# A change to a kernel

A Trainium2 kernel in raw Bass. Each change is traced through the code before it is run; then its result is given, and at the end why.

## The inputs

From the reference program:

~~~python
kernel_name = 'mk_xattn_seq_d1_seqx_r2_ba63a2'
_drawn_inputs = setup_inputs
def setup_inputs(seed: int=0):
    np.random.seed(seed)
    _w = jnp.asarray
    def _rec_inputs():
        import jax
        import jax.numpy as jnp
        _rk = jax.random.key(seed)
        x = -0.0003929 + 0.9999 * jax.random.normal(jax.random.fold_in(_rk, 1), (16, 512, 512), jnp.float32)
        _lenS = 512 - jax.random.randint(jax.random.fold_in(_rk, 7), (16,), 0, max(1, 512 // 4) + 1, jnp.int32)
        _lenS2 = 77 - jax.random.randint(jax.random.fold_in(_rk, 8), (16,), 0, max(1, 77 // 4) + 1, jnp.int32)
        _ctx_1024P = jax.random.normal(jax.random.fold_in(_rk, 11), (16, 16, 512), jnp.float32)
        _ctx_1024c = jax.random.dirichlet(jax.random.fold_in(_rk, 511), 0.3 * jnp.ones((16,), jnp.float32), (16, 77))
        _ctx_1024t = jnp.einsum('bsk,bkd->bsd', _ctx_1024c, _ctx_1024P)
        _ctx_1024t = _ctx_1024t * jax.lax.rsqrt(jnp.mean(jnp.square(_ctx_1024t)) + 1e-12) * 0.953939
        ctx_1024 = 2.81802e-05 + 1.00001 * (_ctx_1024t + 0.3 * jax.random.normal(jax.random.fold_in(_rk, 611), (16, 77, 512), jnp.float32))
        _validS = jnp.arange(512)[None, :] < _lenS[:, None]
        _validS2 = jnp.arange(77)[None, :] < _lenS2[:, None]
        _causal = jnp.tril(jnp.ones((512, 512), dtype=bool))
        mask_BxS_ff1 = jnp.where(jnp.ones((16, 512), dtype=bool), 1.0, 0.0).astype(jnp.float32)
        return (x, ctx_1024, mask_BxS_ff1)
    x, ctx_1024, mask_BxS_ff1 = _rec_inputs()
    def _L0_xattn_setup():
        import jax, jax.numpy as jnp
        import numpy as np
        B, L, D = (8, 1024, 512)
        key = jax.random.key(seed)
        ks = jax.random.split(key, 12)
        s = 1.0 / np.sqrt(D)
        return {'q': jax.random.normal(ks[0], (B, L, D), jnp.float32), 'k': jax.random.normal(ks[1], (B, L, D), jnp.float32), 'v': jax.random.normal(ks[2], (B, L, D), jnp.float32), 'mask': jnp.ones((B, L), jnp.float32), 'Wq': jax.random.normal(ks[3], (D, D), jnp.float32) * s, 'bq': jnp.zeros((D,), jnp.float32), 'Wk': jax.random.normal(ks[4], (D, D), jnp.float32) * s, 'bk': jnp.zeros((D,), jnp.float32), 'Wv': jax.random.normal(ks[5], (D, D), jnp.float32) * s, 'bv': jnp.zeros((D,), jnp.float32), 'Wg': jax.random.normal(ks[6], (2 * D, D), jnp.float32) * (1.0 / np.sqrt(2 * D)), 'bg': jnp.zeros((D,), jnp.float32)}
    _L0_xattn_all = _L0_xattn_setup()
    _L0_xattn_in = {k: v for k, v in _L0_xattn_all.items() if k in ('Wq', 'bq', 'Wk', 'bk', 'Wv', 'bv', 'Wg', 'bg')}
    del _L0_xattn_all
    return {'x': x, 'ctx_1024': ctx_1024, 'mask_BxS_ff1': mask_BxS_ff1, 'L0_xattn_Wq': _L0_xattn_in['Wq'], 'L0_xattn_bq': _L0_xattn_in['bq'], 'L0_xattn_Wk': _L0_xattn_in['Wk'], 'L0_xattn_bk': _L0_xattn_in['bk'], 'L0_xattn_Wv': _L0_xattn_in['Wv'], 'L0_xattn_bv': _L0_xattn_in['bv'], 'L0_xattn_Wg': _L0_xattn_in['Wg'], 'L0_xattn_bg': _L0_xattn_in['bg']}
def setup_inputs(seed=0):
    import zlib
    import numpy as np
    out = dict(_drawn_inputs(seed))
    spreads = {'L0_xattn_bq': (0.0, 0.551),
     'L0_xattn_bk': (0.0, 0.8),
     'L0_xattn_bv': (0.0, 0.1),
     'L0_xattn_bg': (0.0, 0.654)}
    factors = {}
    for name, (base, spread) in spreads.items():
        noise = np.random.default_rng([zlib.crc32(name.encode()), seed]).standard_normal(out[name].shape)
        drawn = base * np.exp(spread * noise) if base else spread * noise
        out[name] = jnp.asarray(drawn.astype(out[name].dtype))
    for name, factor in factors.items():
        out[name] = (out[name] * factor).astype(out[name].dtype)
    return out
~~~

## The kernel

This version passes the check below.

~~~python
from contextlib import ExitStack
import concourse.bass as bass
import concourse.mybir as mybir
from concourse.alu_op_type import AluOpType as ALU
F32 = mybir.dt.float32
F32R = mybir.dt.float32r
ACT = mybir.ActivationFunctionType
AX = mybir.AxisListType
P = 128
B, L, D = 16, 512, 512
S = 77
SP = S + 1
C = D // P
T = L // P
HI, LO = 0, 1
SCALE = float(D) ** -0.5
NT = B * T
KEYS = B * SP
KT = -(-KEYS // P)
KROWS = [min(P, KEYS - k * P) for k in range(KT)]
MB = 3
MCOLS = KEYS // MB
LO_A = 45
LO_B = S - LO_A
K_A, K_B = S + LO_A, S + LO_B
SB_ORDER = [12, 13, 14, 15] + list(range(12))
PRODUCTS = [(HI, HI), (HI, LO), (LO, HI)]
JOBS = [("g", c) for c in range(C)] + [("wqg", c) for c in range(C)]
JOBS += [("mt", m * C + c) for m in range(MB) for c in range(C)]
for _k in range(KT + 1):
    JOBS += [("vT", _k - 1)] if _k else []
    JOBS += [("v", _k)] if _k < KT else []
    JOBS += [("vg", _k - 1)] if _k else []
J = {s: n for n, s in enumerate(JOBS)}
NJ = len(JOBS)
def bank_of(n):
    return n if n < 2 * C else (n - NJ) % 5
def before_in_bank(n):
    return max([m for m in range(n) if bank_of(m) == bank_of(n)], default=-1) + 1
def last_in_bank(i):
    return max(m for m in range(NJ) if bank_of(m) == i) + 1
BASE = 16640
A0 = 0
B0 = 3 * 4096
C0 = B0 + 4096
D0 = C0 + 4096
E0 = D0 + 2 * C * KEYS
F0 = E0 + 4096
V0 = F0 + 4096
G0 = V0 + 4096
H0 = G0 + 3 * 2048
def build(nc, io):
    with ExitStack() as es:
        es.enter_context(nc.sbuf_tensor("slab", [P, 53120], F32))
        def sb(name, at, shape, dt=F32):
            return nc.alloc_sbuf_tensor_at(name, shape, dt, offset=BASE + 4 * at)
        def sem(name):
            return es.enter_context(nc.semaphore(name))
        bank = [es.enter_context(nc.psum_tensor(f"bank{i}", [P, 512], F32)) for i in range(8)]
        gate_ps, attn_ps, sT_ps, score_ps, turn_ps = bank[0:3], bank[3:5], bank[5], bank[6], bank[7]
        u_dram = nc.dram_tensor("u_dram", [2, D], F32, kind="Internal").ap()
        v_dram = nc.dram_tensor("v_dram", [KEYS, 2, 2 * D], F32, kind="Internal").ap()
        wkT = sb("wkT", A0, [P, 2, C, D], F32R)
        wqT = sb("wqT", A0 + 4096, [P, 2, C, D], F32R)
        wg1 = sb("wg1", A0 + 8192, [P, 2, C, D], F32R)
        mt = sb("mt", A0, [P, 2, C, KEYS], F32R)
        vT = [sb(f"vT{i}", A0 + 2 * C * KEYS + i * 1024, [P, 2, C, P], F32R) for i in range(2)]
        g_s = sb("g_s", B0, [P, 2, C, D], F32R)
        wg2 = sb("wg2", B0, [P, 2, C, D], F32R)
        wqg = sb("wqg", C0, [P, 2, C, D], F32R)
        ctxT = sb("ctxT", D0, [P, 2, C, KEYS], F32R)
        zeros = sb("zeros", D0, [P, D], mybir.dt.bfloat16)
        v_ext = [sb(f"v_ext{i}", D0 + i * 2048, [P, 2, 2 * D], F32R) for i in range(2)]
        wT = sb("wT", D0 + 4096, [P, 2, L], F32R)
        sT = sb("sT", D0 + 5120, [S, L])
        shifted = sb("shifted", D0 + 5632, [P, T, S])
        expd = sb("expd", D0 + 5952, [P, T, S])
        w_a = sb("w_a", D0 + 6272, [P, T, K_A])
        w_b = sb("w_b", D0 + 6784, [P, T, K_B])
        wv = sb("wv", E0, [P, 2, C, D], F32R)
        xT = [sb("xT0", F0, [P, 2, C, L], F32R), sb("xT1", E0, [P, 2, C, L], F32R)]
        ctxT_raw = sb("ctxT_raw", F0, [P, C, KEYS])
        wg1T_raw = sb("wg1T_raw", F0, [P, C, D])
        wg2_raw = sb("wg2_raw", F0 + 2048, [P, C, D])
        v_st = [sb(f"v_st{i}", V0 + i * 2048, [P, 2, 2 * D], F32R) for i in range(2)]
        out_sb = sb("out_sb", V0, [P, T, D])
        tanh_sb = sb("tanh_sb", V0 + 2048, [P, 2, D])
        prod_sb = sb("prod_sb", V0 + 3072, [P, 2, D])
        wqT_raw, wkT_raw, wg1_raw = (sb(n, G0 + i * 2048, [P, C, D]) for i, n in enumerate(("wqT_raw", "wkT_raw", "wg1_raw")))
        wq_rows, wv_raw, wk_rows = (sb(n, G0 + i * 2048, [P, C, D]) for i, n in enumerate(("wq_rows", "wv_raw", "wk_rows")))
        ctx_rows = [sb(f"ctx_rows{i}", G0 + i * 2048, [S, 4, D]) for i in range(3)] + [sb("ctx_rows3", F0, [S, 4, D])]
        x_raw = sb("x_raw", G0, [P, C, L])
        x_rows = [sb(f"x_rows{i}", G0 + (i + 1) * 2048, [P, T, D]) for i in range(2)]
        v_f = sb("v_f", H0, [P, D])
        bq_row = sb("bq_row", H0, [P, D])
        vg_f = sb("vg_f", H0 + 512, [P, D])
        bk_row = sb("bk_row", H0 + 512, [P, D])
        btot_pc = sb("btot_pc", H0 + 512, [P, D])
        bv_row = sb("bv_row", H0 + 1024, [P, D])
        btot_row = sb("btot_row", H0 + 1536, [P, D])
        u_row = sb("u_row", H0 + 2048, [P, D])
        dot_tmp = sb("dot_tmp", H0 + 2560, [P, D])
        ident = sb("ident", H0 + 3072, [P, P])
        mask_c = sb("mask_c", H0 + 3200, [P, NT])
        half_mask = sb("half_mask", H0 + 3264, [P, NT])
        sb_c = sb("sb_c", H0 + 3328, [S, B])
        sb_dot = sb("sb_dot", H0 + 3344, [S, B])
        wqbk_c = sb("wqbk_c", H0 + 3360, [P, C])
        u_c = sb("u_c", H0 + 3368, [P, C])
        gb_c = sb("gb_c", H0 + 3376, [P, C])
        bg_c = sb("bg_c", H0 + 3384, [P, C])
        btot_c = sb("btot_c", H0 + 3392, [P, C])
        bqbk = sb("bqbk", H0 + 3400, [P, 1])
        rowmax = sb("rowmax", H0 + 3408, [P, T])
        rowsum = sb("rowsum", H0 + 3416, [P, T])
        rinv = sb("rinv", H0 + 3424, [P, T])
        prob = shifted
        qk_in = [sem(f"qk_in{c}") for c in range(C)]
        wg1_in, ctxT_in = ([sem(f"{w}_in{c}") for c in range(C)] for w in ("wg1", "ctxT"))
        wq_rows_in, wk_rows_in, wg1T_in, wv_in, wg2_in = (sem(n) for n in ("wq_rows_in", "wk_rows_in", "wg1T_in", "wv_in", "wg2_in"))
        ctx_in = [sem(f"ctx_in{i}") for i in range(4)]
        brow_in, bv_in, bg_in, mask_in = sem("brow_in"), sem("bv_in"), sem("bg_in"), sem("mask_in")
        u_out, u_in, gb_out, gb_in = sem("u_out"), sem("u_in"), sem("gb_out"), sem("gb_in")
        v_stored, vg_stored = ([sem(f"{v}_stored{i}") for i in range(2)] for v in ("v", "vg"))
        vext_in = [sem(f"vext_in{i}") for i in range(2)]
        xT_in = [sem(f"xT_in{c}") for c in range(C)]
        x_in = [[sem(f"x_in{i}{t}") for t in range(T)] for i in range(2)]
        stored = [sem(f"stored{t}") for t in range(T)]
        zeros_made = sem("zeros_made")
        ident_zeroed, ident_made, half_made = sem("ident_zeroed"), sem("ident_made"), sem("half_made")
        qk_hi, qk_lo, wg1_hi, wg1_lo = sem("qk_hi"), sem("qk_lo"), sem("wg1_hi"), sem("wg1_lo")
        ctxT_hi, ctxT_lo = sem("ctxT_hi"), sem("ctxT_lo")
        wv_hi, wv_lo, wg2_hi, wg2_lo = sem("wv_hi"), sem("wv_lo"), sem("wg2_hi"), sem("wg2_lo")
        job_done, job_hi, job_drained = sem("job_done"), sem("job_hi"), sem("job_drained")
        v_hi, v_lo, vg_hi, vg_lo = sem("v_hi"), sem("v_lo"), sem("vg_hi"), sem("vg_lo")
        dots_made, btot_made, btot_turned, sb_made = sem("dots_made"), sem("btot_made"), sem("btot_turned"), sem("sb_made")
        xT_hi, xT_lo = sem("xT_hi"), sem("xT_lo")
        sT_done, sT_made, scores_done = sem("sT_done"), sem("sT_made"), sem("scores_done")
        max_made, shift_made, exp_made = sem("max_made"), sem("shift_made"), sem("exp_made")
        sum_made, rinv_made, prob_made = sem("sum_made"), sem("rinv_made"), sem("prob_made")
        prob_hi, prob_split = sem("prob_hi"), sem("prob_split")
        stacked_a, stacked_b = sem("stacked_a"), sem("stacked_b")
        wa_turned, wb_turned, wTa_made, wTb_made = sem("wa_turned"), sem("wb_turned"), sem("wTa_made"), sem("wTb_made")
        gate_done, attn_done = sem("gate_done"), sem("attn_done")
        tanh_made, prod_made, out_made = sem("tanh_made"), sem("prod_made"), sem("out_made")
        DOT = {n: i for i, n in enumerate(
            [("bqbk", 0)] + [("wqbk", c) for c in range(C)] + [("u", c) for c in range(C)]
            + [("gb", c) for c in range(C)] + [("sb", b) for b in SB_ORDER])}
        HALVED = {s: n + 1 for n, s in enumerate(s for s in JOBS if s[0] in ("g", "wqg", "mt", "vT"))}
        x_v = io["x"].rearrange("b (t p) d -> b t p d", p=P)
        out_v = io["out"].rearrange("b (t p) d -> b t p d", p=P)
        def f32(ap):
            return ap.bitcast(F32)
        def row(ap):
            return ap.rearrange("(a n) -> a n", a=1).broadcast_to([P, D])
        def mcols(m):
            return slice((m // C) * MCOLS, (m // C + 1) * MCOLS)
        block = es.enter_context(nc.Block())
        @block.sync
        def _(sync):
            for c in range(C):
                sync.dma_start(wqT_raw[:, c], io["wqT"][:, c]).then_inc(qk_in[c], 16)
            for c in range(C):
                sync.dma_start(wg1_raw[:, c], io["wg1"][:, c]).then_inc(wg1_in[c], 16)
            for c in range(C):
                sync.dma_start(ctxT_raw[:, c], io["ctxT"][:, c]).then_inc(ctxT_in[c], 16)
            sync.dma_start(bk_row[:, :], row(io["bk"])).then_inc(brow_in, 16)
            sync.dma_start(bq_row[:, :], row(io["bq"])).then_inc(brow_in, 16)
            sync.wait_ge(qk_hi, 2 * C)
            sync.wait_ge(qk_lo, 2 * C)
            sync.dma_start(wq_rows[:, :, :], io["wq"]).then_inc(wq_rows_in, 16)
            sync.dma_start(wv_raw[:, :, :], io["wv"]).then_inc(wv_in, 16)
            sync.dma_start(bv_row[:, :], row(io["bv"])).then_inc(bv_in, 16)
            sync.dma_start(bg_c[:, :], io["bg"]).then_inc(bg_in, 16)
            sync.dma_start(mask_c[:, :], io["mask"]).then_inc(mask_in, 16)
            sync.wait_ge(wg1_hi, C)
            sync.wait_ge(wg1_lo, C)
            sync.dma_start(wk_rows[:, :, :], io["wk"]).then_inc(wk_rows_in, 16)
            sync.wait_ge(ctxT_hi, C)
            sync.wait_ge(ctxT_lo, C)
            sync.dma_start(wg2_raw[:, :, :], io["wg2"]).then_inc(wg2_in, 16)
            sync.dma_start(wg1T_raw[:, :, :], io["wg1T"]).then_inc(wg1T_in, 16)
            def load_ctx(i):
                sync.dma_start(ctx_rows[i][:, :, :], io["ctx"][i * 4:(i + 1) * 4].rearrange("b k d -> k b d")).then_inc(ctx_in[i], 16)
            sync.wait_ge(dots_made, DOT["wqbk", C - 1] + 1)
            load_ctx(0)
            sync.wait_ge(wv_hi, C)
            sync.wait_ge(wv_lo, C)
            load_ctx(1)
            sync.wait_ge(dots_made, DOT["u", C - 1] + 1)
            sync.dma_start(u_dram[0].rearrange("(p c) -> p c", p=P), u_c[:, :]).then_inc(u_out, 16)
            load_ctx(2)
            sync.wait_ge(u_out, 16)
            sync.dma_start(u_row[:, :], row(u_dram[0])).then_inc(u_in, 16)
            sync.wait_ge(btot_made, 1)
            sync.dma_start(u_dram[1].rearrange("(p c) -> p c", p=P), btot_c[:, :]).then_inc(gb_out, 16)
            load_ctx(3)
            sync.wait_ge(gb_out, 16)
            sync.dma_start(btot_pc[:, :], row(u_dram[1])).then_inc(gb_in, 16)
            def load_rows(b, t):
                sync.dma_start(x_rows[b % 2][:, t, :], x_v[b, t]).then_inc(x_in[b % 2][t], 16)
            def load_xT(b, chunks=range(C)):
                for c in chunks:
                    sync.dma_start(x_raw[:, c], io["xT"][b, :, c]).then_inc(xT_in[c], 16)
            def store_v(k):
                i, n = k % 2, KROWS[k]
                sync.wait_ge(v_lo, k + 1)
                sync.dma_start(v_dram[k * P:k * P + n, :, 0:D], f32(v_st[i][0:n, :, 0:D])).then_inc(v_stored[i], 16)
            def store_vg(k):
                i, n = k % 2, KROWS[k]
                sync.wait_ge(vg_lo, k + 1)
                sync.dma_start(v_dram[k * P:k * P + n, :, D:2 * D], f32(v_st[i][0:n, :, D:2 * D])).then_inc(vg_stored[i], 16)
            def load_vext(b):
                i, r = b % 2, b * SP
                sync.dma_start(f32(v_ext[i][0:S, 0, :]), v_dram[r:r + S, HI, :]).then_inc(vext_in[i], 16)
                sync.dma_start(f32(v_ext[i][0:S, 1, :]), v_dram[r:r + S, HI, :]).then_inc(vext_in[i], 16)
                sync.dma_start(f32(v_ext[i][S:K_A, 0, :]), v_dram[r:r + LO_A, LO, :]).then_inc(vext_in[i], 16)
                sync.dma_start(f32(v_ext[i][S:K_B, 1, :]), v_dram[r + LO_A:r + S, LO, :]).then_inc(vext_in[i], 16)
            def wait_stored(tiles):
                for i in range(2):
                    sync.wait_ge(v_stored[i], 16 * ((tiles + 1 - i) // 2))
                    sync.wait_ge(vg_stored[i], 16 * ((tiles + 1 - i) // 2))
            for k in range(KT):
                store_v(k)
                if k >= 1:
                    store_vg(k - 1)
                if k == 5:
                    sync.wait_ge(dots_made, DOT["sb", 3] + 1)
                    load_xT(0, (0, 1))
                if k == 6:
                    load_xT(0, (2, 3))
                if k == 7:
                    sync.wait_ge(dots_made, DOT["sb", 7] + 1)
                    load_rows(0, 0)
                    load_rows(0, 1)
                if k == 8:
                    load_rows(0, 2)
                    load_rows(0, 3)
            sync.wait_ge(xT_lo, C)
            load_xT(1)
            sync.wait_ge(job_done, J["v", KT - 1] + 1)
            wait_stored(2)
            load_vext(0)
            load_vext(1)
            store_vg(KT - 1)
            sync.wait_ge(dots_made, DOT["sb", 11] + 1)
            for t in range(T):
                load_rows(1, t)
            wait_stored(KT)
            for b in range(B):
                if 1 <= b < B - 1:
                    sync.wait_ge(attn_done, b * T)
                    load_vext(b + 1)
                if b + 2 < B:
                    sync.wait_ge(xT_lo, (b + 2) * C)
                    load_xT(b + 2)
                for t in range(T):
                    sync.wait_ge(out_made, b * T + t + 1)
                    sync.dma_start(out_v[b, t], out_sb[:, t, :]).then_inc(stored[t], 16)
                    if b + 2 < B:
                        load_rows(b + 2, t)
            for t in range(T):
                sync.wait_ge(stored[t], 16 * B)
        @block.tensor
        def _(pe):
            def products(ps, lhs, rhs, chunks=range(C)):
                for c in chunks:
                    for n, (s, m) in enumerate(PRODUCTS):
                        last = pe.matmul(ps, lhs(s, c), rhs(m, c), start=(c == 0 and n == 0), stop=(c == C - 1 and n == 2))
                return last
            def bank_free(n):
                if before_in_bank(n):
                    pe.wait_ge(job_drained, before_in_bank(n))
            def ps_of(step):
                bank_free(J[step])
                return bank[bank_of(J[step])]
            pe.wait_ge(zeros_made, 1)
            for _ in range(12):
                pe.matmul(turn_ps[:, :], zeros[:, 0:P], zeros[:, :], start=True, stop=True)
            for c in range(C):
                pe.wait_ge(qk_lo, 2 * c + 2)
                for cc in range(C):
                    last = products(bank[bank_of(J["g", cc])][:, :], lambda s, c: wkT[:, s, c, cc * P:(cc + 1) * P],
                                    lambda s, c: wqT[:, s, c, :], (c,))
                    if c == C - 1:
                        last.then_inc(job_done, 1)
            for k in range(C):
                ps = ps_of(("wqg", k))
                for c in range(C):
                    if k == 0:
                        pe.wait_ge(wg1_lo, c + 1)
                    last = products(ps[:, :], lambda s, c: wqT[:, s, c, k * P:(k + 1) * P], lambda s, c: wg1[:, s, c, :], (c,))
                last.then_inc(job_done, 1)
            pe.wait_ge(ctxT_lo, C)
            for m in range(MB * C):
                k = m % C
                ps = ps_of(("mt", m))
                if m == 0:
                    pe.wait_ge(job_drained, J["g", C - 1] + 1)
                products(ps[:, 0:MCOLS], lambda s, c: g_s[:, s, c, k * P:(k + 1) * P],
                         lambda s, c: ctxT[:, s, c, mcols(m)]).then_inc(job_done, 1)
            def turn_v(k):
                n = KROWS[k]
                ps = ps_of(("vT", k))
                pe.wait_ge(job_drained, J["v", k] + 1)
                for c in range(C):
                    last = pe.transpose(ps[:, c * P:c * P + n], v_f[0:n, c * P:(c + 1) * P], ident[0:n, 0:n])
                last.then_inc(job_done, 1)
            def scores_T(b):
                pe.wait_ge(xT_lo, b * C + C)
                if b == 0:
                    pe.wait_ge(job_drained, max(last_in_bank(5), J["mt", MB * C - 1] + 1))
                else:
                    pe.wait_ge(sT_made, b)
                products(sT_ps[0:S, :], lambda s, c: mt[:, s, c, b * SP:b * SP + S], lambda s, c: xT[b % 2][:, s, c, :]).then_inc(sT_done, 1)
            def turn_scores(b):
                pe.wait_ge(sT_made, b + 1)
                if b == 0:
                    pe.wait_ge(job_drained, last_in_bank(6))
                else:
                    pe.wait_ge(wTb_made, b)
                for t in range(T):
                    last = pe.transpose(score_ps[:, t * S:(t + 1) * S], sT[:, t * P:(t + 1) * P], ident[0:S, 0:S])
                last.then_inc(scores_done, 1)
            for k in range(KT + 1):
                if k >= 1:
                    turn_v(k - 1)
                if k < KT:
                    n = KROWS[k]
                    ps = ps_of(("v", k))
                    if k == 0:
                        pe.wait_ge(wv_lo, C)
                    products(ps[0:n, :], lambda s, c: ctxT[:, s, c, k * P:k * P + n], lambda s, c: wv[:, s, c, :]).then_inc(job_done, 1)
                else:
                    scores_T(0)
                if k >= 1:
                    n = KROWS[k - 1]
                    ps = ps_of(("vg", k - 1))
                    if k == 1:
                        pe.wait_ge(wg2_lo, C)
                    pe.wait_ge(job_drained, J["vT", k - 1] + 1)
                    products(ps[0:n, :], lambda s, c: vT[(k - 1) % 2][:, s, c, 0:n], lambda s, c: wg2[:, s, c, :]).then_inc(job_done, 1)
            def gate_main(b, t, chunks=range(C)):
                n, q = b * T + t, slice(t * P, (t + 1) * P)
                if chunks[0] == 0:
                    if n >= 3:
                        pe.wait_ge(tanh_made, n - 2)
                    else:
                        pe.wait_ge(job_drained, last_in_bank(n))
                for c in chunks:
                    for s, m in PRODUCTS:
                        pe.matmul(gate_ps[n % 3][:, :], xT[b % 2][:, s, c, q], wqg[:, m, c, :],
                                  start=(c == 0 and (s, m) == PRODUCTS[0]), stop=False)
            def turn_probs(b):
                pe.wait_ge(prob_split, b + 1)
                pe.wait_ge(stacked_a, b + 1)
                pe.wait_ge(stacked_b, b + 1)
                if b == 0:
                    pe.wait_ge(job_drained, last_in_bank(7))
                for t in range(T):
                    last = pe.transpose(turn_ps[0:K_A, t * P:(t + 1) * P], w_a[:, t, :], ident[:, :])
                last.then_inc(wa_turned, 1)
                for t in range(T):
                    last = pe.transpose(score_ps[0:K_B, t * P:(t + 1) * P], w_b[:, t, :], ident[:, :])
                last.then_inc(wb_turned, 1)
            def attend(b, t):
                n, q, v = b * T + t, slice(t * P, (t + 1) * P), v_ext[b % 2]
                if t == 0:
                    pe.wait_ge(wTa_made, b + 1)
                    pe.wait_ge(wTb_made, b + 1)
                    pe.wait_ge(vext_in[b % 2], 64 * (b // 2 + 1))
                ps = gate_ps[n % 3]
                pe.matmul(ps[:, :], wT[0:K_A, 0, q], v[0:K_A, 0, D:2 * D], start=False, stop=False)
                pe.matmul(ps[:, :], wT[0:K_B, 1, q], v[0:K_B, 1, D:2 * D], start=False, stop=True).then_inc(gate_done, 1)
                if n >= 2:
                    pe.wait_ge(prod_made, n - 1)
                else:
                    pe.wait_ge(job_drained, last_in_bank(3 + n))
                ps = attn_ps[n % 2]
                pe.matmul(ps[:, :], wT[0:K_A, 0, q], v[0:K_A, 0, 0:D], start=True, stop=False)
                pe.matmul(ps[:, :], wT[0:K_B, 1, q], v[0:K_B, 1, 0:D], start=False, stop=True).then_inc(attn_done, 1)
            turn_scores(0)
            for b in range(B):
                more = b + 1 < B
                gate_main(b, 0)
                gate_main(b, 1, range(0, C // 2))
                turn_probs(b)
                gate_main(b, 1, range(C // 2, C))
                attend(b, 0)
                gate_main(b, 2)
                attend(b, 1)
                if more:
                    scores_T(b + 1)
                attend(b, 2)
                gate_main(b, 3, range(0, C // 2))
                if more:
                    turn_scores(b + 1)
                gate_main(b, 3, range(C // 2, C))
                attend(b, 3)
        @block.scalar
        def _(act):
            def hi(dst, src, made):
                act.activation(dst, src, ACT.Copy).then_inc(made, 1)
            def job_hi_of(step, dst, src):
                act.wait_ge(job_done, J[step] + 1)
                act.activation(dst, src, ACT.Copy).then_inc(job_hi, 1)
            def xT_hi_of(b):
                for c in range(C):
                    act.wait_ge(xT_in[c], 16 * (b + 1))
                    act.activation(xT[b % 2][:, HI, c], x_raw[:, c], ACT.Copy).then_inc(xT_hi, 1)
            for c in range(C):
                act.dma_start(wkT_raw[:, c], io["wkT"][:, c]).then_inc(qk_in[c], 16)
            for c in range(C):
                act.wait_ge(qk_in[c], 32)
                hi(wqT[:, HI, c], wqT_raw[:, c], qk_hi)
                hi(wkT[:, HI, c], wkT_raw[:, c], qk_hi)
            for c in range(C):
                act.wait_ge(wg1_in[c], 16)
                hi(wg1[:, HI, c], wg1_raw[:, c], wg1_hi)
            for c in range(C):
                job_hi_of(("g", c), g_s[:, HI, c], bank[bank_of(J["g", c])][:, :])
            for c in range(C):
                act.wait_ge(ctxT_in[c], 16)
                hi(ctxT[:, HI, c], ctxT_raw[:, c], ctxT_hi)
                job_hi_of(("wqg", c), wqg[:, HI, c], bank[bank_of(J["wqg", c])][:, :])
            act.wait_ge(dots_made, DOT["wqbk", C - 1] + 1)
            for m in range(MB * C):
                k = m % C
                act.wait_ge(job_done, J["mt", m] + 1)
                act.activation(mt[:, HI, k, mcols(m)], bank[bank_of(J["mt", m])][:, 0:MCOLS], ACT.Identity,
                               bias=wqbk_c[:, k:k + 1]).then_inc(job_hi, 1)
                if m == 2:
                    act.wait_ge(wv_in, 16)
                    for c in range(C):
                        hi(wv[:, HI, c], wv_raw[:, c], wv_hi)
            act.wait_ge(wg2_in, 16)
            act.wait_ge(job_done, J["mt", MB * C - 1] + 1)
            for c in range(C):
                hi(wg2[:, HI, c], wg2_raw[:, c], wg2_hi)
            for k in range(KT + 1):
                if k >= 1:
                    n = KROWS[k - 1]
                    ps = bank[bank_of(J["vT", k - 1])][:, :].rearrange("p (c k) -> p c k", c=C)
                    job_hi_of(("vT", k - 1), vT[(k - 1) % 2][:, HI, :, 0:n], ps[:, :, 0:n])
                if k < KT:
                    n = KROWS[k]
                    act.wait_ge(job_drained, J["v", k] + 1)
                    if k >= 2:
                        act.wait_ge(v_stored[k % 2], 16 * (k // 2))
                    hi(v_st[k % 2][0:n, HI, 0:D], v_f[0:n, :], v_hi)
                if k == 7:
                    act.wait_ge(dots_made, DOT["sb", 15] + 1)
                    act.wait_ge(wg2_lo, C)
                    xT_hi_of(0)
                if k >= 1:
                    n = KROWS[k - 1]
                    act.wait_ge(job_drained, J["vg", k - 1] + 1)
                    if k - 1 >= 2:
                        act.wait_ge(vg_stored[(k - 1) % 2], 16 * ((k - 1) // 2))
                    hi(v_st[(k - 1) % 2][0:n, HI, D:2 * D], vg_f[0:n, :], vg_hi)
            def exps(b):
                act.wait_ge(shift_made, b + 1)
                act.activation(expd[:, :, :], shifted[:, :, :], ACT.Exp, scale=SCALE).then_inc(exp_made, 1)
            def stack_probs(b):
                act.wait_ge(prob_hi, b + 1)
                act.activation(w_a[:, :, S:K_A], w_a[:, :, 0:LO_A], ACT.Copy).then_inc(stacked_a, 1)
                act.activation(w_b[:, :, S:K_B], w_a[:, :, LO_A:S], ACT.Copy).then_inc(stacked_b, 1)
            def tanh_tile(b, t):
                n = b * T + t
                act.wait_ge(gate_done, n + 1)
                if n >= 2:
                    act.wait_ge(prod_made, n - 1)
                if n < 2:
                    for i in range(2):
                        act.wait_ge(v_stored[i], 16 * ((KT + 1 - i) // 2))
                        act.wait_ge(vg_stored[i], 16 * ((KT + 1 - i) // 2))
                act.activation(tanh_sb[:, n % 2, :], gate_ps[n % 3][:, :], ACT.Tanh, scale=0.5).then_inc(tanh_made, 1)
            exps(0)
            for b in range(B):
                more = b + 1 < B
                stack_probs(b)
                if more:
                    xT_hi_of(b + 1)
                act.wait_ge(wa_turned, b + 1)
                act.activation(wT[0:K_A, 0, :], turn_ps[0:K_A, :], ACT.Copy).then_inc(wTa_made, 1)
                act.wait_ge(wb_turned, b + 1)
                act.activation(wT[0:K_B, 1, :], score_ps[0:K_B, :], ACT.Copy).then_inc(wTb_made, 1)
                tanh_tile(b, 0)
                tanh_tile(b, 1)
                tanh_tile(b, 2)
                if more:
                    exps(b + 1)
                tanh_tile(b, 3)
        @block.vector
        def _(dve):
            def lo(dst, src, hi_, sem_, value, made):
                dve.wait_ge(sem_, value)
                dve.tensor_tensor(dst, src, f32(hi_), ALU.subtract).then_inc(made, 1)
            def job_lo_of(step, dst, src, hi_):
                dve.wait_ge(job_hi, HALVED[step])
                dve.tensor_tensor(dst, src, f32(hi_), ALU.subtract).then_inc(job_drained, 1)
            def dot(name, rows, row_, col):
                if DOT[name]:
                    dve.wait_ge(dots_made, DOT[name])
                dve.tensor_tensor_reduce(dot_tmp[0:rows.shape[0], :], rows, row_, 1.0, 0.0, ALU.mult, ALU.add, col).then_inc(dots_made, 1)
            def ctx_dot(b):
                if b == SB_ORDER[0]:
                    dve.wait_ge(u_in, 16)
                dve.wait_ge(ctx_in[b // 4], 16)
                dot(("sb", b), ctx_rows[b // 4][:, b % 4, :], u_row[0:S, :], sb_dot[:, b:b + 1])
            def add_sb(b):
                dve.wait_ge(sT_done, b + 1)
                dve.tensor_scalar(sT[:, :], sT_ps[0:S, :], sb_c[:, b:b + 1], None, ALU.add).then_inc(sT_made, 1)
            dve.memset(zeros[:, :], 0.0).then_inc(zeros_made, 1)
            for c in range(C):
                lo(wqT[:, LO, c], wqT_raw[:, c], wqT[:, HI, c], qk_hi, 2 * c + 1, qk_lo)
                lo(wkT[:, LO, c], wkT_raw[:, c], wkT[:, HI, c], qk_hi, 2 * c + 2, qk_lo)
            for c in range(C):
                lo(wg1[:, LO, c], wg1_raw[:, c], wg1[:, HI, c], wg1_hi, c + 1, wg1_lo)
            for c in range(C):
                job_lo_of(("g", c), g_s[:, LO, c], bank[bank_of(J["g", c])][:, :], g_s[:, HI, c])
            for c in range(C):
                lo(ctxT[:, LO, c], ctxT_raw[:, c], ctxT[:, HI, c], ctxT_hi, c + 1, ctxT_lo)
                job_lo_of(("wqg", c), wqg[:, LO, c], bank[bank_of(J["wqg", c])][:, :], wqg[:, HI, c])
            dve.wait_ge(brow_in, 32)
            dot(("bqbk", 0), bq_row[:, :], bk_row[:, :], bqbk[:, 0:1])
            dve.wait_ge(wq_rows_in, 16)
            for c in range(C):
                dot(("wqbk", c), wq_rows[:, c], bk_row[:, :], wqbk_c[:, c:c + 1])
            dve.wait_ge(dots_made, DOT["wqbk", C - 1] + 1)
            for m in range(MB * C):
                k = m % C
                dve.wait_ge(job_hi, HALVED["mt", m])
                dve.scalar_tensor_tensor(mt[:, LO, k, mcols(m)], bank[bank_of(J["mt", m])][:, 0:MCOLS], wqbk_c[:, k:k + 1],
                                         f32(mt[:, HI, k, mcols(m)]), ALU.add, ALU.subtract).then_inc(job_drained, 1)
                if m in (2, 3, 4, 5):
                    c = m - 2
                    if c == 0:
                        dve.wait_ge(wk_rows_in, 16)
                    dot(("u", c), wk_rows[:, c], bq_row[:, :], u_c[:, c:c + 1])
                if m in (6, 7, 8, 9):
                    c = m - 6
                    if c == 0:
                        dve.wait_ge(wg1T_in, 16)
                        dve.wait_ge(bg_in, 16)
                    dot(("gb", c), wg1T_raw[:, c], bq_row[:, :], gb_c[:, c:c + 1])
                if m == 10:
                    dve.wait_ge(dots_made, DOT["gb", C - 1] + 1)
                    dve.tensor_tensor(btot_c[:, :], gb_c[:, :], bg_c[:, :], ALU.add).then_inc(btot_made, 1)
                    dve.wait_ge(mask_in, 16)
                    dve.tensor_scalar(half_mask[:, :], mask_c[:, :], 0.5, None, ALU.mult).then_inc(half_made, 1)
            for k in range(KT + 1):
                if k >= 1:
                    n = KROWS[k - 1]
                    ps = bank[bank_of(J["vT", k - 1])][:, :].rearrange("p (c k) -> p c k", c=C)
                    job_lo_of(("vT", k - 1), vT[(k - 1) % 2][:, LO, :, 0:n], ps[:, :, 0:n], vT[(k - 1) % 2][:, HI, :, 0:n])
                if 1 <= k <= B // 2:
                    ctx_dot(SB_ORDER[2 * k - 2])
                if k < KT:
                    n = KROWS[k]
                    if k == 0:
                        dve.wait_ge(bv_in, 16)
                        dve.wait_ge(dots_made, DOT["gb", C - 1] + 1)
                    else:
                        dve.wait_ge(v_hi, k)
                        dve.wait_ge(v_lo, k)
                    dve.wait_ge(job_done, J["v", k] + 1)
                    dve.tensor_tensor(v_f[0:n, :], bank[bank_of(J["v", k])][0:n, :], bv_row[0:n, :], ALU.add).then_inc(job_drained, 1)
                if 1 <= k <= B // 2:
                    ctx_dot(SB_ORDER[2 * k - 1])
                if k == KT:
                    add_sb(0)
                if k >= 1:
                    n = KROWS[k - 1]
                    if k == 1:
                        dve.wait_ge(gb_in, 16)
                        dve.tensor_copy(btot_row[:, :].rearrange("p (c k) -> p c k", c=C),
                                        btot_pc[:, :].rearrange("p (k c) -> p c k", c=C)).then_inc(btot_turned, 1)
                        dve.wait_ge(btot_turned, 1)
                    else:
                        dve.wait_ge(vg_hi, k - 1)
                        dve.wait_ge(vg_lo, k - 1)
                    dve.wait_ge(job_done, J["vg", k - 1] + 1)
                    dve.tensor_tensor(vg_f[0:n, :], bank[bank_of(J["vg", k - 1])][0:n, :], btot_row[0:n, :], ALU.add).then_inc(job_drained, 1)
                if k == KT - 1:
                    dve.wait_ge(dots_made, DOT["sb", SB_ORDER[-1]] + 1)
                    dve.tensor_scalar(sb_c[:, :], sb_dot[:, :], bqbk[0:S, 0:1], None, ALU.add).then_inc(sb_made, 1)
                    dve.wait_ge(sb_made, 1)
            def softmax_max(b):
                sc = score_ps[:, 0:T * S].rearrange("p (t k) -> p t k", t=T)
                dve.wait_ge(scores_done, b + 1)
                dve.tensor_reduce(rowmax[:, :], sc, AX.X, ALU.max).then_inc(max_made, 1)
                dve.wait_ge(max_made, b + 1)
                dve.tensor_tensor(shifted[:, :, :], sc, rowmax[:, :].unsqueeze(2).broadcast_to([P, T, S]), ALU.subtract).then_inc(shift_made, 1)
            def softmax_rest(b):
                dve.wait_ge(exp_made, b + 1)
                dve.tensor_reduce(rowsum[:, :], expd[:, :, :], AX.X, ALU.add).then_inc(sum_made, 1)
                dve.wait_ge(sum_made, b + 1)
                dve.reciprocal(rinv[:, :], rowsum[:, :]).then_inc(rinv_made, 1)
                dve.wait_ge(rinv_made, b + 1)
                dve.tensor_tensor(prob[:, :, :], expd[:, :, :], rinv[:, :].unsqueeze(2).broadcast_to([P, T, S]), ALU.mult).then_inc(prob_made, 1)
                dve.wait_ge(prob_made, b + 1)
                dve.tensor_copy(w_a[:, :, 0:S].bitcast(F32R), prob[:, :, :]).then_inc(prob_hi, 1)
                dve.wait_ge(prob_hi, b + 1)
                dve.tensor_tensor(w_b[:, :, 0:S].bitcast(F32R), prob[:, :, :], w_a[:, :, 0:S], ALU.subtract).then_inc(prob_split, 1)
            def product(b, t):
                n = b * T + t
                dve.wait_ge(tanh_made, n + 1)
                dve.wait_ge(attn_done, n + 1)
                if n >= 2:
                    dve.wait_ge(out_made, n - 1)
                dve.scalar_tensor_tensor(prod_sb[:, n % 2, :], tanh_sb[:, n % 2, :], 1.0, attn_ps[n % 2][:, :],
                                         ALU.add, ALU.mult).then_inc(prod_made, 1)
            def output(b, t):
                n = b * T + t
                dve.wait_ge(prod_made, n + 1)
                dve.wait_ge(x_in[b % 2][t], 16 * (b // 2 + 1))
                if b:
                    dve.wait_ge(stored[t], b * 16)
                elif t == 0:
                    dve.wait_ge(half_made, 1)
                dve.scalar_tensor_tensor(out_sb[:, t, :], prod_sb[:, n % 2, :], half_mask[:, n:n + 1],
                                         x_rows[b % 2][:, t, :], ALU.mult, ALU.add).then_inc(out_made, 1)
            softmax_max(0)
            softmax_rest(0)
            for b in range(B):
                more = b + 1 < B
                product(b, 0)
                output(b, 0)
                product(b, 1)
                output(b, 1)
                if more:
                    add_sb(b + 1)
                product(b, 2)
                if more:
                    softmax_max(b + 1)
                output(b, 2)
                if more:
                    softmax_rest(b + 1)
                product(b, 3)
                output(b, 3)
        @block.gpsimd
        def _(pool):
            def lo(dst, src, hi_, made):
                pool.tensor_tensor(dst, src, f32(hi_), ALU.subtract).then_inc(made, 1)
            def xT_lo_of(b):
                for c in range(C):
                    pool.wait_ge(xT_hi, b * C + c + 1)
                    lo(xT[b % 2][:, LO, c], x_raw[:, c], xT[b % 2][:, HI, c], xT_lo)
            pool.memset(ident[:, :], 0.0).then_inc(ident_zeroed, 1)
            pool.wait_ge(ident_zeroed, 1)
            pool.affine_select(out=ident[:, :], in_=ident[:, :], compare_op=ALU.not_equal, fill=1.0, base=0,
                               pattern=[[-1, P]], channel_multiplier=1).then_inc(ident_made, 1)
            for c in range(C):
                pool.wait_ge(wv_hi, c + 1)
                lo(wv[:, LO, c], wv_raw[:, c], wv[:, HI, c], wv_lo)
            for c in range(C):
                pool.wait_ge(wg2_hi, c + 1)
                lo(wg2[:, LO, c], wg2_raw[:, c], wg2[:, HI, c], wg2_lo)
            for k in range(KT + 1):
                if k < KT:
                    n = KROWS[k]
                    pool.wait_ge(v_hi, k + 1)
                    lo(v_st[k % 2][0:n, LO, 0:D], v_f[0:n, :], v_st[k % 2][0:n, HI, 0:D], v_lo)
                if k == 7:
                    xT_lo_of(0)
                if k >= 1:
                    n = KROWS[k - 1]
                    pool.wait_ge(vg_hi, k)
                    lo(v_st[(k - 1) % 2][0:n, LO, D:2 * D], vg_f[0:n, :], v_st[(k - 1) % 2][0:n, HI, D:2 * D], vg_lo)
            for b in range(1, B):
                xT_lo_of(b)
def kernel(**inputs):
    import numpy as np
    import concourse.bacc as bacc
    from concourse.bass_utils import run_bass_kernel_spmd
    def chunks(w):
        return np.ascontiguousarray(w.reshape(C, P, -1).transpose(1, 0, 2))
    x, ctx = np.asarray(inputs["x"]), np.asarray(inputs["ctx_1024"])
    wq, wk, wv, wg = (np.asarray(inputs[f"L0_xattn_W{n}"]) for n in "qkvg")
    bq, bk, bv, bg = (np.asarray(inputs[f"L0_xattn_b{n}"]) for n in "qkvg")
    ctx_p = np.concatenate([ctx, np.zeros((B, 1, D), ctx.dtype)], axis=1).reshape(KEYS, D)
    laid = {
        "x": np.ascontiguousarray(x),
        "xT": np.ascontiguousarray(x.transpose(0, 2, 1).reshape(B, C, P, L).transpose(0, 2, 1, 3)),
        "ctx": np.ascontiguousarray(ctx.reshape(B, S, C, P).transpose(0, 1, 3, 2).reshape(B, S, D)),
        "ctxT": chunks(ctx_p.T),
        "mask": np.ascontiguousarray(np.asarray(inputs["mask_BxS_ff1"]).reshape(B * T, P).T),
        "wqT": chunks(wq.T), "wq": chunks(wq), "wkT": chunks(wk.T), "wk": chunks(wk), "wv": chunks(wv),
        "wg1": chunks(wg[0:D]), "wg2": chunks(wg[D:2 * D]), "wg1T": chunks(wg[0:D].T),
        "bq": np.ascontiguousarray(bq), "bk": np.ascontiguousarray(bk), "bv": np.ascontiguousarray(bv),
        "bg": np.ascontiguousarray(bg.reshape(C, P).T),
    }
    nc = bacc.Bacc("TRN2", target_bir_lowering=False, num_devices=1)
    arrays, io = {}, {}
    for name, a in laid.items():
        arrays[f"in_{name}"] = a
        io[name] = nc.dram_tensor(f"in_{name}", a.shape, mybir.dt.from_np(a.dtype), kind="ExternalInput").ap()
    io["out"] = nc.dram_tensor("out_y", (B, L, D), F32, kind="ExternalOutput").ap()
    build(nc, io)
    r = run_bass_kernel_spmd(nc, [arrays], core_ids=[0])
    return r.results[0]["out_y"]
~~~

## The check

Each version is built for the chip and then run in the instruction-level simulator with its race detector on. The run must end, and the outputs must be finite and agree with the reference within bounds. A version can fail by a data race, a semaphore race, a deadlock, NaN or inf, wrong values, a read of memory that it has not written, or a refusal by the build. The simulator fills memory that was never written with NaN and refuses most reads of bytes that still belong to an earlier tile.

## Change 1, to the kernel above

~~~diff
--- before.py
+++ after.py
@@ -20,9 +20,10 @@
 KROWS = [min(P, KEYS - k * P) for k in range(KT)]
 MB = 3
 MCOLS = KEYS // MB
-LO_A = 45
-LO_B = S - LO_A
-K_A, K_B = S + LO_A, S + LO_B
+Q = 32
+TOP = 3 * Q
+DUP = S - (TOP - S)
+K_B = TOP + DUP - Q
 SB_ORDER = [12, 13, 14, 15] + list(range(12))
 PRODUCTS = [(HI, HI), (HI, LO), (LO, HI)]
 JOBS = [("g", c) for c in range(C)] + [("wqg", c) for c in range(C)]
@@ -75,8 +76,7 @@
         sT = sb("sT", D0 + 5120, [S, L])
         shifted = sb("shifted", D0 + 5632, [P, T, S])
         expd = sb("expd", D0 + 5952, [P, T, S])
-        w_a = sb("w_a", D0 + 6272, [P, T, K_A])
-        w_b = sb("w_b", D0 + 6784, [P, T, K_B])
+        prob = sb("prob", D0 + 6272, [P, T, TOP])
         wv = sb("wv", E0, [P, 2, C, D], F32R)
         xT = [sb("xT0", F0, [P, 2, C, L], F32R), sb("xT1", E0, [P, 2, C, L], F32R)]
         ctxT_raw = sb("ctxT_raw", F0, [P, C, KEYS])
@@ -114,7 +114,6 @@
         rowmax = sb("rowmax", H0 + 3408, [P, T])
         rowsum = sb("rowsum", H0 + 3416, [P, T])
         rinv = sb("rinv", H0 + 3424, [P, T])
-        prob = shifted
         qk_in = [sem(f"qk_in{c}") for c in range(C)]
         wg1_in, ctxT_in = ([sem(f"{w}_in{c}") for c in range(C)] for w in ("wg1", "ctxT"))
         wq_rows_in, wk_rows_in, wg1T_in, wv_in, wg2_in = (sem(n) for n in ("wq_rows_in", "wk_rows_in", "wg1T_in", "wv_in", "wg2_in"))
@@ -138,9 +137,8 @@
         sT_done, sT_made, scores_done = sem("sT_done"), sem("sT_made"), sem("scores_done")
         max_made, shift_made, exp_made = sem("max_made"), sem("shift_made"), sem("exp_made")
         sum_made, rinv_made, prob_made = sem("sum_made"), sem("rinv_made"), sem("prob_made")
-        prob_hi, prob_split = sem("prob_hi"), sem("prob_split")
-        stacked_a, stacked_b = sem("stacked_a"), sem("stacked_b")
-        wa_turned, wb_turned, wTa_made, wTb_made = sem("wa_turned"), sem("wb_turned"), sem("wTa_made"), sem("wTb_made")
+        prob_twice, turned = sem("prob_twice"), sem("turned")
+        wT_zeroed, wT_top, wTa_made, wTb_made, wT_lo = sem("wT_zeroed"), sem("wT_top"), sem("wTa_made"), sem("wTb_made"), sem("wT_lo")
         gate_done, attn_done = sem("gate_done"), sem("attn_done")
         tanh_made, prod_made, out_made = sem("tanh_made"), sem("prod_made"), sem("out_made")
         DOT = {n: i for i, n in enumerate(
@@ -214,8 +212,9 @@
                 i, r = b % 2, b * SP
                 sync.dma_start(f32(v_ext[i][0:S, 0, :]), v_dram[r:r + S, HI, :]).then_inc(vext_in[i], 16)
                 sync.dma_start(f32(v_ext[i][0:S, 1, :]), v_dram[r:r + S, HI, :]).then_inc(vext_in[i], 16)
-                sync.dma_start(f32(v_ext[i][S:K_A, 0, :]), v_dram[r:r + LO_A, LO, :]).then_inc(vext_in[i], 16)
-                sync.dma_start(f32(v_ext[i][S:K_B, 1, :]), v_dram[r + LO_A:r + S, LO, :]).then_inc(vext_in[i], 16)
+                sync.dma_start(f32(v_ext[i][S:TOP, 0, :]), v_dram[r + DUP:r + S, LO, :]).then_inc(vext_in[i], 16)
+                sync.dma_start(f32(v_ext[i][TOP:P, 0, :]), v_dram[r:r + Q, LO, :]).then_inc(vext_in[i], 16)
+                sync.dma_start(f32(v_ext[i][S:K_B, 1, :]), v_dram[r + DUP - (K_B - S):r + DUP, LO, :]).then_inc(vext_in[i], 16)
             def wait_stored(tiles):
                 for i in range(2):
                     sync.wait_ge(v_stored[i], 16 * ((tiles + 1 - i) // 2))
@@ -224,23 +223,23 @@
                 store_v(k)
                 if k >= 1:
                     store_vg(k - 1)
-                if k == 5:
+                if k == 4:
                     sync.wait_ge(dots_made, DOT["sb", 3] + 1)
                     load_xT(0, (0, 1))
+                if k == 5:
+                    load_xT(0, (2, 3))
                 if k == 6:
-                    load_xT(0, (2, 3))
-                if k == 7:
                     sync.wait_ge(dots_made, DOT["sb", 7] + 1)
                     load_rows(0, 0)
                     load_rows(0, 1)
-                if k == 8:
+                if k == 7:
                     load_rows(0, 2)
                     load_rows(0, 3)
-            sync.wait_ge(xT_lo, C)
-            load_xT(1)
             sync.wait_ge(job_done, J["v", KT - 1] + 1)
             wait_stored(2)
             load_vext(0)
+            sync.wait_ge(xT_lo, C)
+            load_xT(1)
             load_vext(1)
             store_vg(KT - 1)
             sync.wait_ge(dots_made, DOT["sb", 11] + 1)
@@ -318,7 +317,7 @@
                 if b == 0:
                     pe.wait_ge(job_drained, last_in_bank(6))
                 else:
-                    pe.wait_ge(wTb_made, b)
+                    pe.wait_ge(shift_made, b)
                 for t in range(T):
                     last = pe.transpose(score_ps[:, t * S:(t + 1) * S], sT[:, t * P:(t + 1) * P], ident[0:S, 0:S])
                 last.then_inc(scores_done, 1)
@@ -352,32 +351,32 @@
                         pe.matmul(gate_ps[n % 3][:, :], xT[b % 2][:, s, c, q], wqg[:, m, c, :],
                                   start=(c == 0 and (s, m) == PRODUCTS[0]), stop=False)
             def turn_probs(b):
-                pe.wait_ge(prob_split, b + 1)
-                pe.wait_ge(stacked_a, b + 1)
-                pe.wait_ge(stacked_b, b + 1)
+                pe.wait_ge(prob_made, b + 1)
+                pe.wait_ge(prob_twice, b + 1)
                 if b == 0:
                     pe.wait_ge(job_drained, last_in_bank(7))
+                else:
+                    pe.wait_ge(wTb_made, b)
+                    pe.wait_ge(wT_lo, b)
                 for t in range(T):
-                    last = pe.transpose(turn_ps[0:K_A, t * P:(t + 1) * P], w_a[:, t, :], ident[:, :])
-                last.then_inc(wa_turned, 1)
-                for t in range(T):
-                    last = pe.transpose(score_ps[0:K_B, t * P:(t + 1) * P], w_b[:, t, :], ident[:, :])
-                last.then_inc(wb_turned, 1)
+                    last = pe.transpose(turn_ps[0:TOP, t * P:(t + 1) * P], prob[:, t, :], ident[:, :])
+                last.then_inc(turned, 1)
             def attend(b, t):
                 n, q, v = b * T + t, slice(t * P, (t + 1) * P), v_ext[b % 2]
                 if t == 0:
                     pe.wait_ge(wTa_made, b + 1)
                     pe.wait_ge(wTb_made, b + 1)
-                    pe.wait_ge(vext_in[b % 2], 64 * (b // 2 + 1))
+                    pe.wait_ge(wT_lo, b + 1)
+                    pe.wait_ge(vext_in[b % 2], 80 * (b // 2 + 1))
                 ps = gate_ps[n % 3]
-                pe.matmul(ps[:, :], wT[0:K_A, 0, q], v[0:K_A, 0, D:2 * D], start=False, stop=False)
+                pe.matmul(ps[:, :], wT[:, 0, q], v[:, 0, D:2 * D], start=False, stop=False)
                 pe.matmul(ps[:, :], wT[0:K_B, 1, q], v[0:K_B, 1, D:2 * D], start=False, stop=True).then_inc(gate_done, 1)
                 if n >= 2:
                     pe.wait_ge(prod_made, n - 1)
                 else:
                     pe.wait_ge(job_drained, last_in_bank(3 + n))
                 ps = attn_ps[n % 2]
-                pe.matmul(ps[:, :], wT[0:K_A, 0, q], v[0:K_A, 0, 0:D], start=True, stop=False)
+                pe.matmul(ps[:, :], wT[:, 0, q], v[:, 0, 0:D], start=True, stop=False)
                 pe.matmul(ps[:, :], wT[0:K_B, 1, q], v[0:K_B, 1, 0:D], start=False, stop=True).then_inc(attn_done, 1)
             turn_scores(0)
             for b in range(B):
@@ -461,10 +460,16 @@
             def exps(b):
                 act.wait_ge(shift_made, b + 1)
                 act.activation(expd[:, :, :], shifted[:, :, :], ACT.Exp, scale=SCALE).then_inc(exp_made, 1)
-            def stack_probs(b):
-                act.wait_ge(prob_hi, b + 1)
-                act.activation(w_a[:, :, S:K_A], w_a[:, :, 0:LO_A], ACT.Copy).then_inc(stacked_a, 1)
-                act.activation(w_b[:, :, S:K_B], w_a[:, :, LO_A:S], ACT.Copy).then_inc(stacked_b, 1)
+            def high_probs(b):
+                act.wait_ge(turned, b + 1)
+                if b == 0:
+                    act.wait_ge(wT_zeroed, 1)
+                else:
+                    act.wait_ge(attn_done, b * T)
+                act.activation(wT[0:TOP, 0, :], turn_ps[0:TOP, :], ACT.Copy).then_inc(wT_top, 1)
+                act.wait_ge(wT_top, b + 1)
+                act.activation(wT[TOP:P, 0, :], wT[0:Q, 0, :], ACT.Copy).then_inc(wTa_made, 1)
+                act.activation(wT[TOP:P, 1, :], wT[Q:2 * Q, 0, :], ACT.Copy).then_inc(wTb_made, 1)
             def tanh_tile(b, t):
                 n = b * T + t
                 act.wait_ge(gate_done, n + 1)
@@ -478,13 +483,9 @@
             exps(0)
             for b in range(B):
                 more = b + 1 < B
-                stack_probs(b)
+                high_probs(b)
                 if more:
                     xT_hi_of(b + 1)
-                act.wait_ge(wa_turned, b + 1)
-                act.activation(wT[0:K_A, 0, :], turn_ps[0:K_A, :], ACT.Copy).then_inc(wTa_made, 1)
-                act.wait_ge(wb_turned, b + 1)
-                act.activation(wT[0:K_B, 1, :], score_ps[0:K_B, :], ACT.Copy).then_inc(wTb_made, 1)
                 tanh_tile(b, 0)
                 tanh_tile(b, 1)
                 tanh_tile(b, 2)
@@ -598,11 +599,13 @@
                 dve.wait_ge(sum_made, b + 1)
                 dve.reciprocal(rinv[:, :], rowsum[:, :]).then_inc(rinv_made, 1)
                 dve.wait_ge(rinv_made, b + 1)
-                dve.tensor_tensor(prob[:, :, :], expd[:, :, :], rinv[:, :].unsqueeze(2).broadcast_to([P, T, S]), ALU.mult).then_inc(prob_made, 1)
-                dve.wait_ge(prob_made, b + 1)
-                dve.tensor_copy(w_a[:, :, 0:S].bitcast(F32R), prob[:, :, :]).then_inc(prob_hi, 1)
-                dve.wait_ge(prob_hi, b + 1)
-                dve.tensor_tensor(w_b[:, :, 0:S].bitcast(F32R), prob[:, :, :], w_a[:, :, 0:S], ALU.subtract).then_inc(prob_split, 1)
+                if b:
+                    dve.wait_ge(turned, b)
+                dve.tensor_tensor(prob[:, :, 0:S], expd[:, :, :], rinv[:, :].unsqueeze(2).broadcast_to([P, T, S]), ALU.mult).then_inc(prob_made, 1)
+                dve.tensor_tensor(prob[:, :, S:TOP], expd[:, :, DUP:S], rinv[:, :].unsqueeze(2).broadcast_to([P, T, TOP - S]), ALU.mult).then_inc(prob_twice, 1)
+            def low_probs(b):
+                dve.wait_ge(wT_top, b + 1)
+                dve.tensor_tensor(wT[0:S, 1, :], turn_ps[0:S, :], f32(wT[0:S, 0, :]), ALU.subtract).then_inc(wT_lo, 1)
             def product(b, t):
                 n = b * T + t
                 dve.wait_ge(tanh_made, n + 1)
@@ -621,10 +624,14 @@
                     dve.wait_ge(half_made, 1)
                 dve.scalar_tensor_tensor(out_sb[:, t, :], prod_sb[:, n % 2, :], half_mask[:, n:n + 1],
                                          x_rows[b % 2][:, t, :], ALU.mult, ALU.add).then_inc(out_made, 1)
+            dve.wait_ge(job_done, J["v", KT - 1] + 1)
+            dve.memset(f32(wT[2 * Q:TOP, 1, :]), 0.0).then_inc(wT_zeroed, 1)
             softmax_max(0)
             softmax_rest(0)
+            dve.wait_ge(wT_zeroed, 1)
             for b in range(B):
                 more = b + 1 < B
+                low_probs(b)
                 product(b, 0)
                 output(b, 0)
                 product(b, 1)
~~~

### Trace

1. Hunks in order.
- Constants: Q=32, TOP=96, DUP=77-19=58, K_B=96+58-32=122.
- `w_a`, `w_b` go; `prob` becomes its own tile [128,4,96] at D0+6272.
- The alias `prob = shifted` goes.
- New semaphores: `prob_twice`, `turned`, `wT_zeroed`, `wT_top`, `wT_lo`.
- `load_vext`: five DMAs per batch.
- Sync: `load_xT(0)` and `load_rows(0)` move one k earlier; `load_xT(1)` moves behind `load_vext(0)`.
- `turn_scores` waits on `shift_made` instead of `wTb_made`.
- `turn_probs`: one transpose set into bank 7; `attend` contracts over 128 and 122 rows and waits `vext_in` 80 per use.
- ACT: `high_probs` replaces `stack_probs` and the two PSUM copies.
- DVE: two writes of `prob`, `low_probs`, a memset of `wT[64:96,1]`.

2. Arithmetic of the stacking. `prob` columns 0:77 hold p, columns 77:96 hold p[58:77].
- Slot 0 of `wT`: rows 0:77 hi p, rows 77:96 hi p[58:77], rows 96:128 hi p[0:32]. `v_ext` slot 0: rows 0:77 HI v, rows 77:96 LO v[58:77] (19 rows), rows 96:128 LO v[0:32]. The rows match.
- Slot 1 of `wT`: rows 0:77 lo p, rows 77:96 zero, rows 96:128 hi p[32:64], of which 96:122 are read, that is p[32:58]. `v_ext` slot 1 rows 77:122 come from `r + 58 - 45 = r+13` to `r+58`; row 77+j holds LO v[13+j], so row 96 holds v[32] and row 121 holds v[57]. Rows 77:96 hold finite v[13:32] times zero.
- hi·LO covers keys 0:32, 32:58, 58:77, each once. The sum is the same three products as before.

3. Is every row read also written? `v[:,0]` reads 128 rows: written 0:77, 77:96, 96:128. `v[0:122,1]`: written 0:77, 77:122. `wT[:,0]`: 0:96 and 96:128 by ACT. `wT[0:122,1]`: 0:77 by `low_probs`, 64:96 by the memset, 96:128 by ACT. Nothing else aliases D0+4096..5120 after `ctxT`, so rows 77:96 stay zero for all batches. DRAM rows for b=15: r=1170, highest row 1246, below KEYS=1248.

4. `vext_in` counts. Five DMAs give 80. b=0 and b=1 wait 80, b=2 waits 160, b=15 waits 80·8=640. `load_vext(b+1)` is issued only after `attn_done >= b*T`, which covers the last reader of that slot, batch b-1. No later increments can fill an earlier wait. `wait_stored(2)` covers rows 0:256, and batches 0 and 1 need rows up to 154.

5. The memset. Do earlier readers of those bytes (`ctxT`) finish first? `dve.wait_ge(job_done, J["v", KT-1]+1)` covers the last matmul that reads `ctxT`; matmuls complete in program order by the Trainium skill, "PSUM — Partial Sum Buffer". The overlap with `low_probs(0)` on rows 64:77 is closed by `dve.wait_ge(wT_zeroed, 1)`. PE reads it behind `wT_lo`. The first write of `prob` follows the same `job_done` wait in DVE order; its range D0+6272..6656 clears `expd`, which ends at 6260.

6. Operand legality. The ACT copies move 32 partitions from start 0 or 32 to start 96, all on quadrant boundaries; the memset starts at 64. `low_probs` has one PSUM input and one SBUF input, both from partition 0. The memset writes an F32R tile through an `f32` view, as the DMAs into `v_ext` do; whether the builder refuses an fp32 memset feeding a float32r matmul, the Trainium skill does not say. This stays an open risk.

7. Bank 7 between ACT and DVE. ACT reads `turn_ps[0:96]` and increments `wT_top`; `low_probs` waits `wT_top >= b+1` before its read. The two later ACT copies touch SBUF only. The next PE write waits `wT_lo >= b`, which follows both readers. For b=0 `job_drained >= last_in_bank(7)` holds. Bank 7 is clean.

8. Reuse of `wT`. ACT's rewrite for b≥1 waits `attn_done >= 4b`, the last matmul of batch b-1. The earlier DVE read of `wT[0:77,0]` in `low_probs(b-1)` is ordered by `wT_lo` → `turn_probs(b)` → `turned`. ACT's own reads of rows 0:64 in batch b-1 are covered by `wTa_made`, `wTb_made` → `attend(b-1,0)` → `attn_done`. `low_probs(b)` rewrites slot 1 behind `wT_top`, itself behind `attn_done`. Closed.

9. Bank 6 and `sT`. Bank 6 now holds only scores; readers are the reduce and the subtract in `softmax_max(b-1)`, and `shift_made >= b` follows both. `add_sb(b+1)` overwrites `sT`, read by `turn_scores(b)`; DVE has already waited `scores_done >= b+1`.

10. Removed waits in `softmax_rest`: `prob_made`, `prob_hi` on DVE are gone. Three hazards to check.
- `rinv` rewritten in b+1 after two reads in b: DVE waits `wT_top` in `low_probs(b)`, behind `turned`, behind `prob_made` and `prob_twice`. Ordered.
- `expd` rewritten by `exps(b+1)`: ACT waited `turned >= b+1` in `high_probs(b)`. Ordered.
- `shifted` rewritten in `softmax_max(b+1)`: DVE waited `exp_made >= b+1`. Ordered.
- `prob` rewritten: `dve.wait_ge(turned, b)`. The two writes cover disjoint columns.

11. ACT reorder: `xT_hi_of(b+1)` writes `xT[(b+1)%2]`, read by gate matmuls of b-1. `high_probs(b)` waits `attn_done >= 4b` first. For b=0 it writes `xT1` over `wv`; `turned` follows all v jobs on PE. `x_raw` reloads still wait `xT_lo`.

12. Earlier loads. `load_xT(0)` overwrites `ctx_rows0` (batches 0-3) after `dots_made >= DOT["sb",3]+1`. With `SB_ORDER`, DVE does batch 3 at k=4, after `v_f` of k=4 and before `vg_f` of k=3. Sync at k=4 first runs `store_vg(3)`, which needs DVE k=4 to end, so the wait is already met. `load_rows(0,·)` overwrites `ctx_rows1` after batch 7, done at DVE k=6; sync k=6 follows `store_vg(5)`. Both waits are intact.

13. Deadlock. In the store loop sync waits only on work that needs earlier stores. After it, `xT_lo >= 4` comes from pool k=7, which needs loads from sync k=4,5. Steady state: ACT `high_probs(b)` needs `turn_probs(b)`, which needs `softmax_rest(b)` and `wT_lo >= b`, both earlier in DVE order. `gate_main(b,0)` needs `tanh_made >= 4b-2`, `gate_main(b,1)` needs 4b-1, both before `high_probs(b)`. `attend(b,0)` needs `low_probs(b)`, which DVE reaches after `output(b-1,3)`, needing `attend(b-1,3)`, already issued. `xT_hi_of(1)` needs `load_xT(1)`, before `store_vg(9)`. `tanh_tile(0,0)` needs that store, which depends on pool k=10 and so on ACT k=10. No cycle.

14. Weighing. No certain fault appears. The values match the old three-product sum, every row read is written, and each removed wait is replaced by a chain. The riskiest new access is the DVE read of bank 7 beside ACT's, closed by `dve.wait_ge(wT_top, b + 1)`. The remaining doubt is a build refusal of the fp32 memset into `wT` or the partition-shifting ACT copies. The version is expected to pass.

Verdict before the run: it passes the check (chance of passing: 74 in 100).

### Result

The version passed the check.

## Why change 1 passed

A near version failed with a data race:

~~~text
PsumBankConflict: PSUM bank conflict (core 0): DVE READ(bank7) and the earlier Activation READ(bank7) both use PSUM bank 7, partitions 0-31, and nothing orders them: the earlier instruction is Activation instruction #85 and engine DVE is only synchronized with Activation instructions through #84.
Prior Instruction I-3030 : ACT Activation out=[dt.float32r@wT_62_set+98304:[[1024, 32], [1, 512]]] in=[dt.float32@bank7_set:[[512, 32], [1, 512]], 0, 1, 0] func=ActivationFunctionType.Copy  update:S[wTa_made]++1
[cut]
~~~

From that version to this one:

~~~diff
--- before.py
+++ after.py
@@ -468,6 +468,7 @@
                     act.wait_ge(attn_done, b * T)
                 act.activation(wT[0:TOP, 0, :], turn_ps[0:TOP, :], ACT.Copy).then_inc(wT_top, 1)
-                act.activation(wT[TOP:P, 0, :], turn_ps[0:Q, :], ACT.Copy).then_inc(wTa_made, 1)
-                act.activation(wT[TOP:P, 1, :], turn_ps[Q:2 * Q, :], ACT.Copy).then_inc(wTb_made, 1)
+                act.wait_ge(wT_top, b + 1)
+                act.activation(wT[TOP:P, 0, :], wT[0:Q, 0, :], ACT.Copy).then_inc(wTa_made, 1)
+                act.activation(wT[TOP:P, 1, :], wT[Q:2 * Q, 0, :], ACT.Copy).then_inc(wTb_made, 1)
             def tanh_tile(b, t):
                 n = b * T + t
~~~

The tightest place is PSUM bank 7 (`turn_ps`), which this change gives two readers on different engines in the batch loop: ACT in `high_probs` and DVE in `low_probs`. The Trainium skill, "PSUM — Partial Sum Buffer", states the rule: two engines may not access one bank and quadrant at once, even when both only read.

Here ACT reads the bank once, `act.activation(wT[0:TOP, 0, :], turn_ps[0:TOP, :], ACT.Copy).then_inc(wT_top, 1)`, and DVE reads `turn_ps[0:S, :]` behind `dve.wait_ge(wT_top, b + 1)`. The two stacking copies take `wT[0:Q, 0, :]` and `wT[Q:2 * Q, 0, :]` from SBUF, behind `act.wait_ge(wT_top, b + 1)`, which orders ACT's read after its own write.

The near version read `turn_ps[0:Q, :]` and `turn_ps[Q:2 * Q, :]` instead. Those copies come after the increment of `wT_top`, so DVE's wait did not cover them. The message names I-3030, the copy that increments `wTa_made`, on bank 7, partitions 0-31, as Activation instruction #85, with DVE synchronized only through #84. The printed message does not name the DVE instruction; it is likely the subtract in `low_probs`, the only DVE read of that bank in the batch loop. Message and skill page agree. In the earlier kernel's batch loop only ACT read `turn_ps`.

The trace in hindsight. The forecast was right. Step 7 decided it: the later ACT copies touch SBUF only, and `low_probs` waits on `wT_top`.

Step 12 holds: `store_vg(3)` needs `vg_lo >= 4`, hence DVE's `vg_f` write at k=4, which is the last instruction DVE issues there, and the `dots_made` wait itself still guards the batch-3 dot. Step 10's `shifted` line covers only ACT's read, which is now the only one. Step 10 also announces three hazards and lists four. Step 13 is too narrow in "only on work that needs earlier stores": `store_vg(6)` at k=7 also needs `load_xT(0)`, through `xT_hi_of(0)` on ACT, and sync issues those loads earlier, at k=4 and k=5.

Step 6 left the fp32 memset into `wT` open. The build and the simulator accepted it and the partition-shifting copies; on the chip, not run.

To carry over. When a change gives a PSUM bank and quadrant a second reading engine, list every read of that bank and quadrant by the first engine and check that each is ordered behind the second's read, or that the increment the second waits for comes from it or from work ordered behind it. Reads issued after that increment are not ordered by it and can collide, even read against read.
